# Four-batch sixteen-head attention with coherence gating and output projection

A Trainium2 kernel in raw Bass, and a series of changes to it. Each change is traced through the code, then its result is given.

The kernel handles four batches of 512 tokens in 128 steps; in each step the tensor engine forms one pair of score tiles, ACT exponentiates them into `probs`, and later matmuls weigh the values into `o_ps`. Query and key rows are split into high and low parts, written to a DRAM scratch and read back by the sync queue into `stack`, where a further row carries the negated score maxima. Most projections, maxima, transposes and output tiles run as jobs at the steps of `JOB_AT`, each in one of three PSUM banks given by `JOB_BANK`. Five engine programs run side by side, and explicit semaphore counts order every exchange between them.

## The inputs

The reference program's inputs, by name, type and shape:

~~~text
x: float32 [4, 512, 256]
cond_256: float32 [4, 64]
L0_cond_Wqkv: float32 [768, 256]
L0_cond_bqkv: float32 [768]
L0_cond_Wout: float32 [256, 256]
L0_cond_bout: float32 [256]
L0_cond_Wc1: float32 [256, 320]
L0_cond_bc1: float32 [256]
L0_cond_Wc2: float32 [16, 256]
L0_cond_bc2: float32 [16]
L0_cond_We1: float32 [256, 64]
L0_cond_be1: float32 [256]
L0_cond_We2: float32 [256, 256]
L0_cond_be2: float32 [256]
L0_cond_ln_g: float32 [256]
L0_cond_ln_b: float32 [256]
L1_cond_q_right: float32 [4, 64]
L1_cond_spectral_gate: float32 [1, 1, 1, 64]
~~~

## The kernel

This version passes the check below. Parts that the changes do not touch are left out, as marked.

~~~python
from contextlib import ExitStack
import concourse.bass as bass
from concourse import mybir
ALU = mybir.AluOpType
ACT = mybir.ActivationFunctionType
AX_X = mybir.AxisListType.X
F32 = mybir.dt.float32
F32R = mybir.dt.float32r
P = 128
B, S, E = 4, 512, 256
H, HD, CD = 16, 16, 64
KT = E // P
IT = S // P
HG = 4
G = H // HG
GF = HG * HD
VW = 32
FI = 0.3 * 0.7
COH_EPS = 1e-8
LN_EPS = 1e-5
SCALE = float(HD) ** -0.5
TERMS = 3
MAX_ROW = TERMS * HD
HALF = P // 2
PAIRS = H // 2
K_LO, Q_LO = 0, 2
PER = G * IT * 2
GS = IT * 2
STEPS = B * PER
RING = 6
SMAX = 3
def pair_of(s):
    b, r = divmod(s, PER)
    return b, r // GS, s % IT, r % GS // IT
def step_of(b, g, j, pp):
    return PER * b + GS * g + IT * pp + j
def av_step(n):
    return GS * (n // IT) + IT + 1 + n % IT
AHEAD = 6
FIRST_TILES = (2, 0, 0, 1, 1, 2, 1, 2, 1, 1, 2, 1, 2, 2, 0)
LEAD = AHEAD + sum(FIRST_TILES) - len(FIRST_TILES)
GP = 2
BP = G * GP
WARM = 4
FIRST, MIDDLE, LAST = range(3)
TILE_PLACES = {0: (FIRST, LAST), 5: (FIRST, LAST), 6: (MIDDLE,), 7: (FIRST, LAST), 8: (LAST,), 10: (FIRST, LAST),
               11: (LAST,), 12: (MIDDLE, LAST), 13: (MIDDLE, LAST)}
def smax_at(s):
    if s < len(FIRST_TILES):
        u = AHEAD + sum(FIRST_TILES[:s])
        return range(u, u + FIRST_TILES[s])
    return range(s + LEAD, min(s + LEAD + 1, STEPS))
def smax_of(u):
    b, r = divmod(u, PER)
    return b, r // GS, r % GS // IT, r % IT
JOB_STEP = {"q0": 1 - PER, "k0": 4 - PER, "q1": 9 - PER, "k1": 12 - PER, "v0": 17 - PER, "v1": 20 - PER,
            "coh0": 25 - PER, "coh1": 28 - PER, **{f"max{r}": IT * r - 5 for r in range(BP)},
            "tokens0": 11, "tokens1": 19, "tokens2": 27, "tokens3": PER + 3, "back0": 27, "back1": PER + 11,
            "out0": PER + 18, "out1": PER + 26, "out2": PER + 34, "out3": PER + 42}
JOB_STEP_OF = {0: {"q0": -4, "k0": -3, "q1": -2, "k1": -1, "cond": -1, "v0": 0, "max1": 1, "v1": 1, "coh0": 2,
                   "coh1": 3, "max2": 6, "z": 5, "amap0": 6, "max3": 9, "amap1": 10, "max4": 12, "field_pre": 13,
                   "field_pair": 21, "field_logits": 24, "back0": 35},
               1: {"q0": 10 - PER, "k0": 12 - PER, "q1": 17 - PER, "k1": 18 - PER, "v0": 20 - PER, "coh0": 25 - PER,
                   "v1": 26 - PER, "coh1": 28 - PER},
               B - 2: {"back1": PER + 9, "out0": PER + 12, "out1": PER + 17, "out2": PER + 18, "out3": PER + 20},
               B - 1: {"back0": 22}}
FIRST_JOBS = ("v0", "v1", "coh0", "coh1")
RANK = ["cond", *(f"max{r}" for r in range(BP)), "tokens0", "tokens1", "tokens2", "tokens3", "back0", "back1", "z",
        "field_pre", "amap0", "amap1", "field_pair", "field_logits", "out0", "out1", "out2", "out3",
        "q0", "k0", "q1", "k1", "v0", "v1", "coh0", "coh1"]
BANK_OF = {("cond", 0): 2, ("k0", 0): 1, ("k1", 0): 1, ("v1", 0): 2, ("coh1", 0): 1,
           ("z", 0): 1, ("field_pre", 0): 1, ("max2", 0): 1, ("max3", 0): 0, ("max4", 0): 1, ("amap1", 0): 1, ("field_pair", 0): 1, ("field_logits", 0): 1,
           ("k1", 1): 1, ("v1", 1): 1, ("back1", B - 1): 0}
def with_maxima(b):
    return {"zT": 3, "field": 6} if b == 0 else {"z": 2, "zT": 3, "field": 6}
def job_steps():
    when = {}
    for b in range(B):
        for name, t in {**JOB_STEP, **JOB_STEP_OF.get(b, {})}.items():
            if not (b == 0 and name == "max0") and not (b == B - 1 and name.startswith("out")):
                when[name, b] = PER * b + t
    return when
JOB_AT = job_steps()
def job_rank(job):
    return JOB_AT[job], job[0] not in FIRST_JOBS or job[1] > 0, RANK.index(job[0])
JOB_ORDER = sorted(JOB_AT, key=job_rank)
LAST_OUT = STEPS - GS + 1
LAST_OUT_STEPS = {LAST_OUT + i: i for i in range(IT)}
WIDE = STEPS - LEAD + 2
def job_bank(job):
    name = job[0].rstrip("01234567")
    if name == "max":
        return BANK_OF.get(job, int(job[0][-1]) % 2)
    return BANK_OF.get(job, {"tokens": 2, "back": 1, "out": 1}.get(name, 0))
def job_banks():
    bank, before, last = {}, {}, {0: None, 1: None, 2: None}
    for job in JOB_ORDER:
        k = job_bank(job)
        bank[job], before[job], last[k] = k, last[k], job
    return bank, before, last[1]
JOB_BANK, JOB_BEFORE, LAST_IN_1 = job_banks()
X_HIGH = {7: [(1, 0)], 8: [(1, 1)], **{PER * (b - 2) + 14 + 4 * k: [(b, k)] for b in range(2, B) for k in range(KT)}}
def filled_before(job):
    return sum(JOB_BANK[other] == JOB_BANK[job] for other in JOB_ORDER[:JOB_ORDER.index(job)])
def st_pair(s):
    return 1 if s >= WIDE and (s - WIDE) % 2 else 0
def st_before(s):
    return s - 2 if s >= WIDE + 1 else s - 1
ROW_BV, ROW_BOUT, ROW_END = 0, 256, 512
FROW_BE2, FROW_LNG, FROW_LNB, FROW_END = 0, 256, 512, 768
COL_BQK, COL_BC1, COL_BE1, COL_LOW, COL_BC2, COL_DIR, COL_DIR_LOW, COL_END = 0, 4, 6, 8, 10, 11, 15, 19
W64_E1, W64_C1, W64_COND, W64_QR, W64_GATE, W64_QUAT, W64_SIGN, W64_END = 0, 256, 512, 516, 520, 521, 553, 585
LEFT = [[(1, 0), (-1, 1), (-1, 2), (-1, 3)], [(1, 1), (1, 0), (-1, 3), (1, 2)],
        [(1, 2), (1, 3), (1, 0), (-1, 1)], [(1, 3), (-1, 2), (1, 1), (1, 0)]]
RIGHT = [[(1, 0), (1, 1), (1, 2), (1, 3)], [(-1, 1), (1, 0), (-1, 3), (1, 2)],
         [(-1, 2), (1, 3), (1, 0), (-1, 1)], [(-1, 3), (-1, 2), (1, 1), (1, 0)]]
def wait(eng, sem, value):
    if value > 0:
        eng.wait_ge(sem, value)
def build(nc, x, xT, wqkT, wvcT, wdir, wc2T, we2T, woutT, w64, rows, frows, cols, pe_table, identity, ones, out):
    with ExitStack() as ctx:
        def sb(name, shape, dt=F32):
            return ctx.enter_context(nc.sbuf_tensor(name, shape, dt))
        def sem(name):
            return ctx.enter_context(nc.semaphore(name))
# ... lines 126 to 130 left out
        wf = sb("wf", [P, KT, E])
        wc2 = sb("wc2", [P, KT, VW])
        c64 = sb("c64", [CD, W64_END])
        row = sb("row", [P, ROW_END])
# ... lines 135 to 152 left out
        max_rows = sb("max_rows", [2 * IT, P], F32R)
        warm = sb("warm", [P, E])
        probs = sb("probs", [P, RING, 2, S])
        v_new = sb("v_new", [P, IT, E])
# ... lines 157 to 185 left out
        def rows_of(b, n):
            if (b, n) == (0, 1):
                return second_f, second_hi, second_lo
            return qk_f[:, :, :], qk_hi[:, :, :], qk_lo[:, :, :]
        w_dir = y[:, 0].rearrange("p i e -> p (i e)").rearrange("p (n a k m) -> p n a k m", n=2, a=2, k=KT)
        smax_all = ctx.enter_context(nc.psum_tensor("smax_ps", [P, SMAX, S], F32))
        st_all = ctx.enter_context(nc.psum_tensor("st_ps", [P, 2, S], F32))
        o_ps = ctx.enter_context(nc.psum_tensor("o_ps", [P, S], F32))
        job_ps = [ctx.enter_context(nc.psum_tensor(f"job_ps{i}", [P, S], F32)) for i in range(2)] + [o_ps]
        def st_banks(s):
            return smax_all[:, 1:3] if st_pair(s) else st_all[:, :, :]
        def direct_bank(pp, side):
            return ((st_all[:, 0], st_all[:, 1]), (o_ps[:, :], st_all[:, 0]))[pp][side]
        def last_out_bank(i):
            return smax_all[:, 0] if i < 2 else job_ps[1][:, :]
        scratch = nc.dram_tensor("qk_scratch", (2, 2, TERMS, P, S), F32, kind="Internal").ap()
        fa_rows = nc.dram_tensor("fa_rows", (B, S), F32, kind="Internal").ap()
        ones_copy = nc.dram_tensor("ones_copy", (1, (PAIRS - GP) * S), F32, kind="Internal").ap()
        ld_col, ld_wqk, ld_wvc, ld_w64, ld_row = map(
            sem, ("ld_col", "ld_wqk", "ld_wvc", "ld_w64", "ld_row"))
        ld_frow = sem("ld_frow")
        ld_we2, ld_wc2, ld_ident, ld_pe, ld_wo = map(sem, ("ld_we2", "ld_wc2", "ld_ident", "ld_pe", "ld_wo"))
        ld_ones = sem("ld_ones")
        ld_wdir = [sem(f"ld_wdir{pp}") for pp in range(2)]
        ld_x, ld_tok = sem("ld_x"), sem("ld_tok")
        ld_x_first = [sem(f"ld_x_first{k}") for k in range(KT)]
        maxA_filled = sem("maxA_filled")
        w_hi_done, w_lo_done, x_hi_done, x_lo_done = map(sem, ("w_hi_done", "w_lo_done", "x_hi_done", "x_lo_done"))
        dir_filled, dir_hi_done, dir_lo_done = map(sem, ("dir_filled", "dir_hi_done", "dir_lo_done"))
        job_filled = [sem(f"job_filled{i}") for i in range(3)]
        qk_f_done, qk_hi_done, qk_lo_done, qk_written = map(
            sem, ("qk_f_done", "qk_hi_done", "qk_lo_done", "qk_written"))
        stack_loaded = [sem(f"stack_loaded{g}") for g in range(G)]
        ones_filled, warm_set = sem("ones_filled"), sem("warm_set")
        smax_filled, smax_reduced = sem("smax_filled"), sem("smax_reduced")
        max_rows_done, max_loaded = sem("max_rows_done"), sem("max_loaded")
        st_filled, exp_done, av_done, o_raw_done = map(sem, ("st_filled", "exp_done", "av_done", "o_raw_done"))
        v_new_done, v_ready, v_blank = sem("v_new_done"), sem("v_ready"), sem("v_blank")
        v_pairs_done, v_sum_done = sem("v_pairs_done"), sem("v_sum_done")
        h_ready, zs_done, ez_done, coh_done = map(sem, ("h_ready", "zs_done", "ez_done", "coh_done"))
        last_out_filled = sem("last_out_filled")
        norm_step, fvec_done, oT_ready = sem("norm_step"), sem("fvec_done"), sem("oT_ready")
        y_done, out_ready = sem("y_done"), sem("out_ready")
        out_stored = [sem(f"out_stored{n}") for n in range(2)]
        pool_step = sem("pool_step")
        map_spread, amap_done, wf_done = sem("map_spread"), sem("amap_done"), sem("wf_done")
        hE_done, fld_done, fpair_done, frecip_done = map(sem, ("hE_done", "fld_done", "fpair_done", "frecip_done"))
        fdev_done, fsq_done = sem("fdev_done"), sem("fsq_done")
        fpairT_done, fmax_done, fexp_done, fatt_done = map(
            sem, ("fpairT_done", "fmax_done", "fexp_done", "fatt_done"))
        fa_written, fa_loaded = sem("fa_written"), sem("fa_loaded")
        QK = ("q0", "k0", "q1", "k1")
        def read_out(job, b):
            n = int(job[-1]) if job[-1].isdigit() else 0
            if job in QK:
                return qk_f_done, 4 * b + QK.index(job) + 1
            for beside, r in with_maxima(b).items():
                if job == f"max{r}":
                    return {"z": zs_done, "zT": ez_done, "field": fvec_done}[beside], b + 1
            return {
                "v": (v_new_done, 2 * b + n + 1), "max": (max_rows_done, BP * b + n + 1),
                "coh": (h_ready, KT * b + n + 1), "z": (zs_done, b + 1),
                "tokens": (norm_step, 3 * (G * b + n) + 3), "back": (oT_ready, KT * b + n + 1),
                "out": (out_ready, IT * b + n + 1), "cond": (hE_done, 4), "field_pre": (fld_done, 1),
                "amap": (amap_done, n + 1), "field_pair": (fpairT_done, 1), "field_logits": (fexp_done, 1),
            }[job.rstrip("01234567")]
        def job_due(job, b, s):
            return JOB_AT.get((job, b)) == s
        def filled(eng, job, b):
            eng.wait_ge(job_filled[JOB_BANK[job, b]], filled_before((job, b)) + 1)
            return job_ps[JOB_BANK[job, b]]
        def maxima_to_stack(eng, p):
            eng.dma_start(stack[MAX_ROW::HALF, 0, p % BP, :].bitcast(F32).rearrange("a (i p) -> a i p", p=P),
                          max_rows[:, :].bitcast(F32)).then_inc(max_loaded, 16)
        block = ctx.enter_context(nc.Block())
        @block.sync
        def _(sp):
            sp.dma_start(w_dir[:, 0], wdir[0]).then_inc(ld_wdir[0], 16)
            sp.dma_start(col[:, :], cols).then_inc(ld_col, 16)
            sp.dma_start(w_dir[:, 1], wdir[1]).then_inc(ld_wdir[1], 16)
            sp.dma_start(ident[:, :], identity).then_inc(ld_ident, 16)
            sp.dma_start(ones_copy, ones).then_inc(ld_ones, 16)
            sp.dma_start(w_raw[:, :, 2 * E:4 * E],
                         wvcT.rearrange("(k p) n -> p k n", p=P)).then_inc(ld_wvc, 16)
            sp.dma_start(c64[:, :], w64).then_inc(ld_w64, 16)
            sp.dma_start(wc2[:, :, :], wc2T.rearrange("(k p) n -> p k n", p=P)).then_inc(ld_wc2, 16)
            sp.dma_start(row[:, :], rows.to_broadcast([P, ROW_END])).then_inc(ld_row, 16)
            sp.wait_ge(ld_ones, 16)
            for a in range(2):
                at = a * HALF + MAX_ROW
                sp.dma_start(stack[at:at + 1, 1, GP:PAIRS].bitcast(F32),
                             ones_copy.rearrange("o (n s) -> o n s", s=S)).then_inc(ones_filled, 16)
            def load_x(b):
                wait(sp, x_lo_done, b)
                if b == 1:
                    sp.wait_ge(dir_filled, 4)
                sp.dma_start(x_raw[:, :, :],
                             xT.rearrange("(k p) (b s) -> b p k s", p=P, b=B)[b]).then_inc(ld_x, 16)
            def load_tokens(b):
                wait(sp, y_done, b)
                sp.dma_start(x_tok[:, :, :], x.rearrange("b (i p) e -> b p i e", p=P)[b]).then_inc(ld_tok, 16)
            def write_hi(b, n, side):
                if b:
                    for g in (2 * n, 2 * n + 1):
                        wait(sp, stack_loaded[g], 32 * (b if g else b - 1))
                sp.wait_ge(qk_hi_done, 4 * b + 2 * n + side + 1)
                dst = scratch[n, side].rearrange("t p s -> p t s")
                dst = dst[:, 1:3] if side else dst[:, 0:2]
                sp.dma_start(dst, rows_of(b, n)[1][:, side].bitcast(F32).unsqueeze(1).to_broadcast([P, 2, S])
                             ).then_inc(qk_written, 16)
            def write_lo(b, n, side):
                sp.wait_ge(qk_lo_done, 4 * b + 2 * n + side + 1)
                sp.dma_start(scratch[n, side, K_LO if side else Q_LO],
                             rows_of(b, n)[2][:, side].bitcast(F32)).then_inc(qk_written, 16)
            def read_stack(b, g):
                wait(sp, st_filled, 2 * (PER * (b - 1) + GS * (g + 1)) if b else 0)
                sp.wait_ge(qk_written, 64 * (2 * b + g // 2 + 1))
                for a in range(2):
                    first = g % 2 * HG + 2 * a
                    src = scratch[g // 2].rearrange("a t (r h) s -> (t r) a h s", h=P // HD)
                    sp.dma_start(stack[a * HALF:a * HALF + MAX_ROW, :, 2 * g:2 * g + 2, :].bitcast(F32),
                                 src[:, :, first:first + 2, :]).then_inc(stack_loaded[g], 16)
            def load_maxima(p):
                sp.wait_ge(max_rows_done, p + 1)
                wait(sp, st_filled, 2 * IT * (p - BP + 1))
                maxima_to_stack(sp, p)
            def load_field(b):
                wait(sp, oT_ready, KT * b)
                sp.dma_start(fa_now[:, :], fa_rows[b:b + 1].to_broadcast([P, S])).then_inc(fa_loaded, 16)
            def store(b, half):
                sp.wait_ge(out_ready, IT * b + 2 * half + 2)
                dst = out.rearrange("b (i p) e -> b p i e", p=P)[b]
                sp.dma_start(dst[:, 2 * half:2 * half + 2, :],
                             y[:, b % 2, 2 * half:2 * half + 2, :]).then_inc(out_stored[b % 2], 16)
            for side in range(2):
                write_hi(0, 0, side)
                write_lo(0, 0, side)
            read_stack(0, 1)
            for side in range(2):
                write_hi(0, 1, side)
                write_lo(0, 1, side)
            sp.wait_ge(max_loaded, 16 * 2)
            read_stack(0, 2)
            load_x(1)
            sp.dma_start(we2[:, :, :], we2T.rearrange("(k p) n -> p k n", p=P)).then_inc(ld_we2, 16)
            sp.dma_start(frow[:, :], frows.to_broadcast([B, FROW_END])).then_inc(ld_frow, 16)
            load_maxima(2)
            read_stack(0, 3)
            sp.dma_start(wo[:, :, :], woutT.rearrange("(k p) n -> p k n", p=P)).then_inc(ld_wo, 16)
            sp.dma_start(pe_tab[:, :], pe_table).then_inc(ld_pe, 16)
            load_maxima(3)
            load_tokens(0)
            load_maxima(4)
            load_x(2)
            write_hi(1, 0, 0)
            write_lo(1, 0, 0)
            write_hi(1, 0, 1)
            write_lo(1, 0, 1)
            load_maxima(5)
            read_stack(1, 0)
            read_stack(1, 1)
            load_maxima(6)
# ... lines 348 to 358 left out
            for b in range(1, B):
# ... lines 360 to 362 left out
                if b + 2 < B:
                    load_x(b + 2)
                load_maxima(BP * b + 2)
                if more:
# ... lines 367 to 393 left out
                else:
                    load_maxima(BP * b + 8)
            for half in range(2):
                store(B - 1, half)
            for n in range(2):
                sp.wait_ge(out_stored[n], 16 * B)
        @block.gpsimd
        def _(pool):
            count = [0]
            def chain(ins):
                ins.then_inc(pool_step, 1)
                count[0] += 1
                pool.wait_ge(pool_step, count[0])
            def w_low(n, c0, c1):
                pool.wait_ge(w_hi_done, n + 1)
                nc.gpsimd.tensor_tensor(w_lo[:, :, c0:c1], w_raw[:, :, c0:c1], w_hi[:, :, c0:c1].bitcast(F32),
                                        ALU.subtract).then_inc(w_lo_done, 1)
            def x_low(b):
                pool.wait_ge(x_hi_done, 2 * b + 2)
                nc.gpsimd.tensor_tensor(x_lo[:, b % 2], x_raw[:, :, :], x_hi[:, b % 2].bitcast(F32),
                                        ALU.subtract).then_inc(x_lo_done, 1)
            def qk_high(b, n, side):
                qk_f_of, qk_hi_of, _ = rows_of(b, n)
                pool.wait_ge(qk_f_done, 4 * b + 2 * n + side + 1)
                pool.wait_ge(qk_written, 64 * (2 * b + n))
                nc.gpsimd.tensor_copy(qk_hi_of[:, side, :], qk_f_of[:, side, :]).then_inc(qk_hi_done, 1)
# ... lines 420 to 447 left out
            def y_bias(b):
                pool.wait_ge(ld_tok, 16 * (b + 1))
                chain(nc.gpsimd.tensor_tensor(x_tok[:, :, :], x_tok[:, :, :],
                                              row[:, ROW_BOUT:ROW_BOUT + E].unsqueeze(1).to_broadcast([P, IT, E]),
                                              ALU.add))
            def y_product(b, k):
                if k == 0:
                    wait(pool, out_stored[b % 2], 32 * (b // 2))
                dst, a, s = y_parts(y[:, b % 2], tmp, x_tok[:, :, :], IT)[k]
                chain(nc.gpsimd.tensor_tensor(dst, a, s, ALU.mult))
# ... lines 458 to 506 left out
            def qk_split(b, n, side):
                qk_high(b, n, side)
                qk_low(b, n, side)
            wf_parts = y_parts(wf[:, :, :], tmp[:, 0:KT], wo[:, :, :], KT)
            def wf_product(k):
                chain(nc.gpsimd.tensor_tensor(*wf_parts[k], ALU.mult))
            def wf_sum():
                return nc.gpsimd.tensor_tensor(wf[:, :, :], wf[:, :, :], tmp[:, 0:KT], ALU.add)
# ... lines 515 to 570 left out
        def _(act):
            def x_high(b):
                for k in range(KT):
                    act.wait_ge(ld_x_first[k], 16)
                nc.scalar.activation(x_hi[:, b % 2], x_raw[:, :, :], ACT.Copy).then_inc(x_hi_done, 2)
            def x_high_half(b, k):
                act.wait_ge(ld_x, 16 * b)
                wait(act, h_ready, KT * (b - 1))
                wait(act, v_new_done, 2 * (b - 1))
                nc.scalar.activation(x_hi[:, b % 2, k], x_raw[:, k], ACT.Copy).then_inc(x_hi_done, 1)
            def w_high(loaded, value, c0, c1):
                act.wait_ge(loaded, value)
                nc.scalar.activation(w_hi[:, :, c0:c1], w_raw[:, :, c0:c1], ACT.Copy).then_inc(w_hi_done, 1)
# ... lines 584 to 602 left out
            def max_row(b, r):
# ... lines 604 to 607 left out
                else:
                    ps = filled(act, f"max{r}", b)
                wait(act, max_loaded, 16 * p)
                nc.scalar.activation(max_rows[:, :], ps[0:2 * IT, 0:P], ACT.Copy, scale=-1.0).then_inc(max_rows_done, 1)
                for beside, at in with_maxima(b).items():
# ... lines 613 to 620 left out
            def coherence_rows(b, ps):
                nc.scalar.activation(zs[:, :], ps, ACT.Identity,
                                     bias=col[:, COL_BC2:COL_BC2 + 1]).then_inc(zs_done, 1)
            def field_sums(b, ps):
                wait(act, oT_ready, KT * b)
                nc.scalar.activation(fvec[:, :], ps[:, 0:KT], ACT.Copy).then_inc(fvec_done, 1)
            def coherence_exp(b, ps):
                wait(act, coh_done, b)
                z4 = ps.rearrange("p (i w) -> p i w", w=VW)
                nc.scalar.activation(ez[:, :, :], z4[:, :, 0:H], ACT.Exp, scale=-1.0).then_inc(ez_done, 1)
            def attention_out(b, g):
                act.wait_ge(av_done, IT * (G * b + g + 1))
                wait(act, norm_step, 3 * (G * b + g))
                nc.scalar.activation(o_raw[:, :], o_ps[:, :], ACT.Copy).then_inc(o_raw_done, 1)
            def map_rows(n):
                ps = filled(act, f"amap{n}", 0)
                nc.scalar.activation(amap[:, 2 * n:2 * n + 2].rearrange("p c k d -> p (c k d)"), ps[:, :],
                                     ACT.Copy).then_inc(amap_done, 1)
            def field_rows():
                ps = filled(act, "field_pre", 0)
                nc.scalar.activation(fld[:, 0, :], ps[0:B, 0:E], ACT.Copy, accum_out=fstat[:, 0:1]).then_inc(fld_done, 1)
            def field_squares():
                act.wait_ge(fdev_done, 1)
                nc.scalar.activation(fld[:, 2, :], fld[:, 1, :], ACT.Square, accum_out=fstat[:, 2:3]).then_inc(fsq_done, 1)
            def field_turned():
                ps = filled(act, "field_pair", 0)
                nc.scalar.activation(fpairT[:, :], ps[:, 0:B], ACT.Copy).then_inc(fpairT_done, 1)
            def field_exp():
                ps = filled(act, "field_logits", 0)
                act.wait_ge(fmax_done, 1)
                nc.scalar.activation(fexp[:, :], ps[0:B, :], ACT.Exp, bias=fstat[:, 5:6],
                                     accum_out=fstat[:, 6:7]).then_inc(fexp_done, 1)
            def exponentials(s):
# ... lines 654 to 657 left out
                nc.scalar.activation(probs[:, s % RING].rearrange("p a s -> p (a s)"),
                                     st_banks(s).rearrange("p a s -> p (a s)"), ACT.Exp,
                                     scale=SCALE).then_inc(exp_done, 1)
            def read_small(s):
                for b in range(B):
# ... lines 663 to 691 left out
            act.dma_start(w_raw[:, :, 0:2 * E], wqkT.rearrange("(k p) n -> p k n", p=P)).then_inc(ld_wqk, 16)
            act.wait_ge(warm_set, 1)
            nc.scalar.activation(zs[0:1, 0:1], warm[0:1, 0:1], ACT.Exp)
            x_high(0)
# ... lines 696 to 726 left out
        def _(dve):
            def direct_low(pp, side):
# ... lines 729 to 731 left out
                nc.vector.scalar_tensor_tensor(out=stack[:, side, pp, :], in0=ps,
                                               scalar=col[:, COL_DIR + n:COL_DIR + n + 1],
                                               in1=stack[:, side, pp, :].bitcast(F32),
                                               op0=ALU.add, op1=ALU.subtract).then_inc(dir_lo_done, 1)
            def values(b, half):
                ps = filled(dve, f"v{half}", b)
                if half == 0:
# ... lines 739 to 745 left out
            def coherence(b):
                dve.wait_ge(ez_done, b + 1)
                nc.vector.tensor_scalar(coh[:, :, :], ez[:, :, :], COH_EPS / (1.0 - FI), (1.0 + COH_EPS) / (1.0 - FI),
                                        ALU.mult, ALU.add).then_inc(coh_done, 1)
# ... lines 750 to 769 left out
            def output(b, i):
                ps = filled(dve, f"out{i}", b)
                if i == 0:
                    dve.wait_ge(y_done, b + 1)
                nc.vector.tensor_tensor(y[:, b % 2, i, :], ps[:, 0:E], y[:, b % 2, i, :], ALU.add).then_inc(out_ready, 1)
            def last_output(half):
                dve.wait_ge(last_out_filled, half + 1)
                dve.wait_ge(y_done, B)
                dst = y[:, (B - 1) % 2, 2 * half:2 * half + 2, :]
                nc.vector.tensor_tensor(dst, last_out_bank(2 * half).rearrange("p (i e) -> p i e", i=2), dst,
                                        ALU.add).then_inc(out_ready, 2)
            def reduce_scores(u):
                b, g, pp, i = smax_of(u)
# ... lines 783 to 796 left out
            def read_jobs(s):
                for b in range(B):
# ... lines 799 to 806 left out
                    if job_due("field_logits", b, s):
                        ps = filled(dve, "field_logits", 0)
                        nc.vector.tensor_reduce(fstat[:, 5:6], ps[0:B, :], AX_X, ALU.max,
                                                negate=True).then_inc(fmax_done, 1)
                    for i in range(IT):
                        if job_due(f"out{i}", b, s):
                            output(b, i)
                    for half in range(2):
                        if job_due(f"v{half}", b, s):
                            values(b, half)
            nc.vector.memset(warm[:, :], 1.0).then_inc(warm_set, 1)
            dve.wait_ge(x_hi_done, 2)
            nc.vector.tensor_tensor(x_lo[:, 0], x_raw[:, :, :], x_hi[:, 0].bitcast(F32),
# ... lines 820 to 842 left out
        def _(pe):
# ... lines 844 to 880 left out
            def direct(pp, side, k):
                if k == 0:
                    pe.wait_ge(ld_wdir[pp], 16)
                    wait(pe, dir_lo_done, 1 if pp and side else 0)
                if pp == side == 0:
                    pe.wait_ge(ld_x_first[k], 16)
                ins = nc.tensor.matmul(direct_bank(pp, side), w_dir[:, pp, side, k], x_raw[:, k, :], start=(k == 0),
                                       stop=(k == KT - 1))
                if k == KT - 1:
                    ins.then_inc(dir_filled, 1)
            def coherence_rows(b, ps):
                pe.wait_ge(h_ready, KT * (b + 1))
                if b == 0:
                    pe.wait_ge(ld_wc2, 16)
                for k in range(KT):
                    for i in range(IT):
# ... lines 897 to 899 left out
            def coherence_turned(b, ps):
                pe.wait_ge(zs_done, b + 1)
                return nc.tensor.transpose(ps, zs[:, :], ident[:, :])
# ... lines 903 to 922 left out
            def by_tokens(b, g):
                ps, done = claim(f"tokens{g}", b)
                pe.wait_ge(o_raw_done, G * b + g + 1)
                for i in range(IT):
                    ins = nc.tensor.transpose(ps[:, i * P:(i + 1) * P], o_raw[:, i * P:(i + 1) * P], ident[:, :])
                ins.then_inc(done, 1)
            def by_features(b, blk):
                ps, done = claim(f"back{blk}", b)
                pe.wait_ge(norm_step, 3 * (G * b + 2 * blk + 2))
                for i in range(IT):
                    ins = nc.tensor.transpose(ps[:, i * P:(i + 1) * P], o_tok[:, i, blk * P:(blk + 1) * P], ident[:, :])
                ins.then_inc(done, 1)
# ... lines 935 to 943 left out
            def last_output(i, k):
                if k == 0 and i == 0:
                    pe.wait_ge(oT_ready, KT * (B - 1) + 1)
                    pe.wait_ge(smax_reduced, 2 * STEPS)
                if k == 0 and i == 2:
                    pe.wait_ge(*read_out(*LAST_IN_1))
                if k == 1 and i == 0:
                    pe.wait_ge(oT_ready, KT * B)
                at = i % 2 * E
                ins = nc.tensor.matmul(last_out_bank(i)[:, at:at + E], oT[:, (B - 1) % 2, k, i * P:(i + 1) * P], wf[:, k, :],
                                       start=(k == 0 and i % 2 == 0), stop=(k == 1 and i % 2 == 1))
                if k == 1 and i % 2 == 1:
                    ins.then_inc(last_out_filled, 1)
            def conditions():
                ps, done = claim("cond", 0)
                pe.wait_ge(ld_w64, 16)
                for n, c0 in enumerate((W64_C1, W64_C1 + P, W64_E1, W64_E1 + P)):
                    ins = nc.tensor.matmul(ps[:, n * B:(n + 1) * B], c64[:, c0:c0 + P], c64[:, W64_COND:W64_COND + B],
                                           start=True, stop=True)
                ins.then_inc(done, 1)
            def map_rows(n):
                ps, done = claim(f"amap{n}", 0)
                pe.wait_ge(map_spread, 1)
                nc.tensor.matmul(ps[:, :], n_ones[:, :], prod[0:CD, 2 * n:2 * n + 2].rearrange("d c k e -> d (c k e)"),
                                 start=True, stop=True).then_inc(done, 1)
            def field_rows():
                ps, done = claim("field_pre", 0)
# ... lines 971 to 973 left out
                for k in range(KT):
                    nc.tensor.matmul(ps[0:B, 0:E], hE[:, k, :], we2[:, k, :], start=(k == 0), stop=False)
                ins = nc.tensor.matmul(ps[0:B, 0:E], n_ones[0:1, 0:B], frow[0:1, FROW_BE2:FROW_BE2 + E], start=False,
                                       stop=True)
                ins.then_inc(done, 1)
            def field_turned():
                ps, done = claim("field_pair", 0)
                pe.wait_ge(fpair_done, 1)
                nc.tensor.transpose(ps[:, 0:B], fpair[:, :], ident[0:B, 0:B]).then_inc(done, 1)
            def field_logits():
                ps, done = claim("field_logits", 0)
                pe.wait_ge(fpairT_done, 1)
                pe.wait_ge(ld_pe, 16)
                nc.tensor.matmul(ps[0:B, :], fpairT[:, :], pe_tab[:, :], start=True, stop=True).then_inc(done, 1)
            def scores_for_max(u):
                b, g, pp, i = smax_of(u)
                if b == 0 and g == 0:
                    pe.wait_ge(dir_lo_done, 2 * (pp + 1))
                elif u % GS == 0:
                    pe.wait_ge(stack_loaded[g], 32 * (b + 1 if g else b))
                wait(pe, smax_reduced, 2 * u + 2 - SMAX)
                for a in range(2):
                    at = a * HALF
                    nc.tensor.matmul(smax_all[:, (2 * u + a) % SMAX], stack[at:at + MAX_ROW, 0, 2 * g + pp, i * P:(i + 1) * P],
                                     stack[at:at + MAX_ROW, 1, 2 * g + pp, :],
                                     start=True, stop=True).then_inc(smax_filled, 1)
            def scores(s):
                b, g, j, pp = pair_of(s)
                if j == 0:
                    pe.wait_ge(max_loaded, 16 * (s // IT + 1))
                if s == GS:
                    pe.wait_ge(ones_filled, 32)
                wait(pe, exp_done, st_before(s) + 1)
                if s == WIDE + 1:
                    pe.wait_ge(smax_reduced, 2 * STEPS)
                banks = st_banks(s)
                if s == 0:
                    pe.wait_ge(dir_lo_done, 4)
                for a in range(2):
                    at = a * HALF
                    nc.tensor.matmul(banks[:, a], stack[at:at + MAX_ROW + 1, 1, 2 * g + pp, j * P:(j + 1) * P],
                                     stack[at:at + MAX_ROW + 1, 0, 2 * g + pp, :],
                                     start=True, stop=True).then_inc(st_filled, 1)
            def weigh_values(n):
                b, g, j = n // (G * IT), n // IT % G, n % IT
                pe.wait_ge(exp_done, step_of(b, g, j, 1) + 1)
                if j == 0:
                    if n == 0:
                        pe.wait_ge(v_blank, 2)
                        pe.wait_ge(*read_out("v1", 0))
                    pe.wait_ge(v_ready, G * b + g + 1)
                    wait(pe, norm_step, 3 * (G * b + g))
                for h in range(HG):
                    a, pp = divmod(h, 2)
                    ins = nc.tensor.matmul(o_ps[h * VW:(h + 1) * VW, :], vals[:, j, HG * g + h, :],
                                           probs[:, step_of(b, g, j, pp) % RING, a, :], start=(j == 0),
                                           stop=(j == IT - 1))
                ins.then_inc(av_done, 1)
            def first_jobs(s):
                for job in ("v0", "v1", "coh0", "coh1"):
                    if job_due(job, 0, s):
                        project(job, 0)
# ... lines 1036 to 1057 left out
                        map_rows(n)
                if job_due("field_pair", 0, s):
                    field_turned()
                if job_due("field_logits", 0, s):
                    field_logits()
                for b in range(B):
                    for i in range(IT):
                        if job_due(f"out{i}", b, s):
                            output(b, i)
                for b in range(1, B):
                    for job in QK + ("v0", "v1", "coh0", "coh1"):
                        if job_due(job, b, s):
                            project(job, b)
            def tiles_at(s, place):
                places = TILE_PLACES.get(s, (FIRST,))
                for n, u in enumerate(smax_at(s)):
                    if places[n] == place:
                        scores_for_max(u)
            def stay_warm(times):
                pe.wait_ge(exp_done, STEPS)
                for _ in range(times):
                    nc.tensor.matmul(st_all[:, 0, 0:P], warm[:, 0:P], warm[:, 0:P], start=True, stop=True)
            pe.wait_ge(warm_set, 1)
            for _ in range(WARM):
                nc.tensor.matmul(o_ps[:, 0:E], warm[:, 0:P], warm[:, :], start=True, stop=True)
            direct(0, 0, 0)
            direct(0, 0, 1)
            direct(0, 1, 0)
            direct(0, 1, 1)
            direct(1, 0, 0)
            direct(1, 0, 1)
            scores_for_max(0)
            project("q0", 0, range(2 * KT))
            scores_for_max(1)
            project("k0", 0, range(2 * KT))
            scores_for_max(2)
            project("q0", 0, range(2 * KT, 3 * KT))
            project("k0", 0, range(2 * KT, 3 * KT))
            scores_for_max(3)
            direct(1, 1, 0)
            direct(1, 1, 1)
            maxima_rows(0, 0)
            project("q1", 0)
            scores_for_max(4)
            project("k1", 0)
            scores_for_max(5)
            conditions()
            for s in range(STEPS):
                scores(s)
                tiles_at(s, FIRST)
                for n in range(B * G * IT):
                    if av_step(n) == s:
                        weigh_values(n)
                tiles_at(s, MIDDLE)
                jobs(s)
                tiles_at(s, LAST)
                if s in LAST_OUT_STEPS:
                    last_output(LAST_OUT_STEPS[s], 0)
            weigh_values(B * G * IT - 1)
            stay_warm(1)
            by_tokens(B - 1, G - 1)
            stay_warm(2)
            by_features(B - 1, 1)
            stay_warm(1)
            for i in range(IT):
                last_output(i, 1)
def kernel(x, cond_256, L0_cond_Wqkv, L0_cond_bqkv, L0_cond_Wout, L0_cond_bout, L0_cond_Wc1, L0_cond_bc1,
           L0_cond_Wc2, L0_cond_bc2, L0_cond_We1, L0_cond_be1, L0_cond_We2, L0_cond_be2, L0_cond_ln_g,
           L0_cond_ln_b, L1_cond_q_right, L1_cond_spectral_gate):
    import numpy as np
    import concourse.bacc as bacc
    from concourse.bass_utils import run_bass_kernel_spmd
    f = lambda a: np.asarray(a)
    inv = np.float32(10000.0) ** (np.arange(0, E, 2, dtype=np.float32) / np.float32(E))
    table = np.sin(np.arange(S, dtype=np.float32)[None, :] / inv[:, None]).astype(np.float32)
    zeros = lambda *shape: np.zeros(shape, np.float32)
    parts, signs = zeros(CD, 2, 4, 4), zeros(CD, 2, 4, 4)
    q_left, q_right = f(cond_256).reshape(4, CD), f(L1_cond_q_right).reshape(4, CD)
    for k in range(4):
        for c in range(4):
            signs[:, 0, k, c], n = LEFT[c][k]
            parts[:, 0, k, c] = q_left[n]
            signs[:, 1, k, c], n = RIGHT[k][c]
            parts[:, 1, k, c] = q_right[n]
    w64 = np.concatenate([f(L0_cond_We1).T, f(L0_cond_Wc1)[:, E:].T, q_left.T, q_right.T,
                          f(L1_cond_spectral_gate).reshape(CD, 1), parts.reshape(CD, 32), signs.reshape(CD, 32)],
                         axis=1)
    by_part = lambda a: a.reshape(4, P // HD, HD, -1).transpose(0, 2, 1, 3).reshape(2 * E, -1)
    wqkv, bqkv = f(L0_cond_Wqkv), f(L0_cond_bqkv)
    def direct(a):
        a = a[:2 * E].reshape(2, H, HD, -1)
        placed = zeros(2, 2, 2, HALF, a.shape[-1])
        for half in range(2):
            for t in range(TERMS):
                for pp in range(2):
                    placed[pp, :, half, t * HD:(t + 1) * HD] = a[:, 2 * half + pp]
        return placed.reshape(2, 2, P, -1)
    direct_bias = direct(bqkv).reshape(2, 2, 2, HALF)
    direct_bias[:, 1, :, MAX_ROW] = 1.0
    is_low = zeros(2, 2, HALF)
    is_low[0, :, Q_LO * HD:(Q_LO + 1) * HD] = is_low[1, :, K_LO * HD:(K_LO + 1) * HD] = 1.0
    low_bias = np.where(is_low > 0, direct_bias, np.float32(0)).reshape(4, P)
    direct_bias, low = direct_bias.reshape(4, P), is_low.reshape(2, P)
    rows = np.concatenate([bqkv[2 * E:], f(L0_cond_bout)])[None, :]
    frows = np.concatenate([f(L0_cond_be2), f(L0_cond_ln_g), f(L0_cond_ln_b)])[None, :]
    bc2, wc2 = zeros(IT, VW), zeros(VW, E)
    bc2[:, :H], wc2[:H] = f(L0_cond_bc2), f(L0_cond_Wc2)
    cols = np.concatenate([by_part(bqkv[:2 * E]).reshape(4, P), f(L0_cond_bc1).reshape(2, P),
                           f(L0_cond_be1).reshape(2, P), low, bc2.reshape(1, P), direct_bias, low_bias]).T
    arrays = {
        "x": f(x), "xT": f(x).reshape(B * S, E).T,
        "wqkT": by_part(wqkv[:2 * E]).T, "wvcT": np.concatenate([wqkv[2 * E:], f(L0_cond_Wc1)[:, :E]]).T,
        "wdir": direct(wqkv).reshape(2, 2, P, KT, P).transpose(0, 4, 1, 3, 2), "wc2T": wc2.T, "we2T": f(L0_cond_We2).T, "woutT": f(L0_cond_Wout).T, "w64": w64,
        "rows": rows, "frows": frows, "cols": cols, "pe_table": table, "identity": np.eye(P, dtype=np.float32),
        "ones": np.ones((1, (PAIRS - GP) * S), np.float32),
    }
    arrays = {name: np.ascontiguousarray(a) for name, a in arrays.items()}
    nc = bacc.Bacc("TRN2", target_bir_lowering=False, num_devices=1)
    aps = [nc.dram_tensor(name, a.shape, F32, kind="ExternalInput").ap() for name, a in arrays.items()]
    out = nc.dram_tensor("out", (B, S, E), F32, kind="ExternalOutput").ap()
    build(nc, *aps, out)
    return run_bass_kernel_spmd(nc, [arrays], core_ids=[0]).results[0]["out"]
~~~

## The check

Each version is built for the chip and then run in the instruction-level simulator with its race detector on. The run must end, and the outputs must be finite and agree with the reference within bounds. A version can fail by a data race (a PSUM bank conflict among them), a semaphore race, a deadlock, NaN or inf, wrong values, a read of memory that it has not written, or a refusal by the build. The simulator fills memory that was never written with NaN and refuses most reads of bytes that still belong to an earlier tile.

## Change 1, to the kernel above

~~~diff
--- before.py
+++ after.py
@@ -41,7 +41,6 @@
 LEAD = AHEAD + sum(FIRST_TILES) - len(FIRST_TILES)
 GP = 2
 BP = G * GP
-WARM = 4
 FIRST, MIDDLE, LAST = range(3)
 TILE_PLACES = {0: (FIRST, LAST), 5: (FIRST, LAST), 6: (MIDDLE,), 7: (FIRST, LAST), 8: (LAST,), 10: (FIRST, LAST),
                11: (LAST,), 12: (MIDDLE, LAST), 13: (MIDDLE, LAST)}
@@ -99,7 +98,7 @@
         bank[job], before[job], last[k] = k, last[k], job
     return bank, before, last[1]
 JOB_BANK, JOB_BEFORE, LAST_IN_1 = job_banks()
-X_HIGH = {7: [(1, 0)], 8: [(1, 1)], **{PER * (b - 2) + 14 + 4 * k: [(b, k)] for b in range(2, B) for k in range(KT)}}
+X_HIGH = {5: [(1, 0)], 6: [(1, 1)], **{PER * (b - 2) + 14 + 4 * k: [(b, k)] for b in range(2, B) for k in range(KT)}}
 def filled_before(job):
     return sum(JOB_BANK[other] == JOB_BANK[job] for other in JOB_ORDER[:JOB_ORDER.index(job)])
 def st_pair(s):
@@ -268,7 +267,6 @@
             sp.dma_start(w_raw[:, :, 2 * E:4 * E],
                          wvcT.rearrange("(k p) n -> p k n", p=P)).then_inc(ld_wvc, 16)
             sp.dma_start(c64[:, :], w64).then_inc(ld_w64, 16)
-            sp.dma_start(wc2[:, :, :], wc2T.rearrange("(k p) n -> p k n", p=P)).then_inc(ld_wc2, 16)
             sp.dma_start(row[:, :], rows.to_broadcast([P, ROW_END])).then_inc(ld_row, 16)
             sp.wait_ge(ld_ones, 16)
             for a in range(2):
@@ -324,9 +322,9 @@
             for side in range(2):
                 write_hi(0, 1, side)
                 write_lo(0, 1, side)
-            sp.wait_ge(max_loaded, 16 * 2)
+            load_x(1)
+            sp.dma_start(wc2[:, :, :], wc2T.rearrange("(k p) n -> p k n", p=P)).then_inc(ld_wc2, 16)
             read_stack(0, 2)
-            load_x(1)
             sp.dma_start(we2[:, :, :], we2T.rearrange("(k p) n -> p k n", p=P)).then_inc(ld_we2, 16)
             sp.dma_start(frow[:, :], frows.to_broadcast([B, FROW_END])).then_inc(ld_frow, 16)
             load_maxima(2)
@@ -1073,13 +1071,6 @@
                 for n, u in enumerate(smax_at(s)):
                     if places[n] == place:
                         scores_for_max(u)
-            def stay_warm(times):
-                pe.wait_ge(exp_done, STEPS)
-                for _ in range(times):
-                    nc.tensor.matmul(st_all[:, 0, 0:P], warm[:, 0:P], warm[:, 0:P], start=True, stop=True)
-            pe.wait_ge(warm_set, 1)
-            for _ in range(WARM):
-                nc.tensor.matmul(o_ps[:, 0:E], warm[:, 0:P], warm[:, :], start=True, stop=True)
             direct(0, 0, 0)
             direct(0, 0, 1)
             direct(0, 1, 0)
@@ -1114,11 +1105,8 @@
                 if s in LAST_OUT_STEPS:
                     last_output(LAST_OUT_STEPS[s], 0)
             weigh_values(B * G * IT - 1)
-            stay_warm(1)
             by_tokens(B - 1, G - 1)
-            stay_warm(2)
             by_features(B - 1, 1)
-            stay_warm(1)
             for i in range(IT):
                 last_output(i, 1)
 def kernel(x, cond_256, L0_cond_Wqkv, L0_cond_bqkv, L0_cond_Wout, L0_cond_bout, L0_cond_Wc1, L0_cond_bc1,
~~~

The change drops the `WARM` and `stay_warm` matmuls with their waits, moves batch 1's `x_high_half` calls to steps 5 and 6, removes the sync wait on `max_loaded`, and reorders the `wc2` and `load_x(1)` loads. Two things are to be checked: whether every wait ahead of `load_x(1)` can be met before ACT blocks on `ld_x`, and whether remaining waits order the tensor engine's PSUM writes without `warm_set` and `stay_warm`.

Ahead of `load_x(1)` the sync queue holds the constant loads, `sp.wait_ge(ld_ones, 16)`, eight `write_hi`/`write_lo` transfers and `read_stack(0, 1)`. The writes need `qk_hi_done` and `qk_lo_done` up to 4, from q0, k0, q1 and k1, due at steps -4 to -1; `read_stack(0, 1)` needs `qk_written` at 64, four transfers of 16. `load_x(1)` adds `x_lo_done` at 1 and `dir_filled` at 4, complete with `direct(1, 1, 1)` before step 0. ACT first waits for `ld_x` in step 5, so no circle forms. The one `wc2` transfer follows `load_x(1)` and gives `coherence_rows` its 16. `load_maxima(2)` still follows 32 on `max_loaded`, through `wait(act, max_loaded, 16 * p)` ahead of `max_rows_done` 3.

The prologue matmuls wrote `o_ps[:, 0:E]`, which `direct(1, 0, 0)` overwrites with `start=True`; `direct(0, 0, 0)` has its own waits on `ld_wdir[0]` and `ld_x_first[0]`. ACT keeps its `warm_set` wait. At the end `weigh_values(63)` itself waits for `exp_done` at 127 + 1 = `STEPS`, and `by_tokens` waits for `o_raw_done` at 16.

Verdict: it passes the check.

Result: the version passed the check.

## Change 2, on top of change 1

~~~diff
--- before.py
+++ after.py
@@ -267,6 +267,7 @@
             sp.dma_start(w_raw[:, :, 2 * E:4 * E],
                          wvcT.rearrange("(k p) n -> p k n", p=P)).then_inc(ld_wvc, 16)
             sp.dma_start(c64[:, :], w64).then_inc(ld_w64, 16)
+            sp.dma_start(wc2[:, :, :], wc2T.rearrange("(k p) n -> p k n", p=P)).then_inc(ld_wc2, 16)
             sp.dma_start(row[:, :], rows.to_broadcast([P, ROW_END])).then_inc(ld_row, 16)
             sp.wait_ge(ld_ones, 16)
             for a in range(2):
~~~

The change adds a `dma_start` of `wc2T` into `wc2`, incrementing `ld_wc2`, between the `c64` and `row` loads, while the existing one after `load_x(1)` stays. Two things are to be checked: whether every write to `wc2` has landed when `coherence_rows` reads it after waiting for `ld_wc2` at 16, and whether the two transfers into `wc2` are ordered with each other.

`wc2` now has two writers on the sync queue, one between the `c64` and `row` loads and one behind `load_x(1)`. Each carries `.then_inc(ld_wc2, 16)`, so the semaphore ends at 32. The reader, `coherence_rows`, waits `pe.wait_ge(ld_wc2, 16)` for `b == 0`; its other wait, `h_ready` at KT * 1 = 2, speaks of batch 0's hidden rows and of neither transfer. The early transfer alone can bring the count to 16. The tensor engine then passes and reads `wc2` while the later transfer may still be writing the same bytes. No printed line waits for 32, so nothing orders that second write before the read: a data race on `wc2`.

Between the two `dma_start` lines the sync engine never waits on `ld_wc2`. The Trainium skill's page on DMA says that one queue starts descriptors in order without ordering their writes, so their place on one queue does not by itself order the two transfers. Both copy the same `wc2T`, so their landing order cannot change the contents, and a read after one full copy would get right values.

Verdict: it fails with a data race.

Result: the version failed with a data race.

~~~text
RaceCondition: Single-core race (core 0)
READ(wc2) without proper synchronization with prior op WRITE(wc2) that updates ld_wc2 to 32, but this READ only waited on ld_wc2 >= 16. The prior op is SDMA packets on HWDGE queue of SP (qSPDynamicHW) engines 0,1,2,3,4,5,6,7,8,9,10,11,12,13,14,15 (#22 on engine 0).
Prior Instruction I-86 :  SP DMACopy out=[dt.float32@wc2_set:[[64, 128], [32, 2], [1, 32]]] in=[dt.float32@wc2T_set:[[32, 128], [4096, 2], [1, 32]]] queue=qSPDynamicHW mode=Copy oob_is_err=True cce_op=AluOpType.bypass single_packet=False ant_dge_precooked=True  update:S[ld_wc2]+=16
[cut]
~~~

## Change 3, to the kernel above

~~~diff
--- before.py
+++ after.py
@@ -99,7 +99,7 @@
         bank[job], before[job], last[k] = k, last[k], job
     return bank, before, last[1]
 JOB_BANK, JOB_BEFORE, LAST_IN_1 = job_banks()
-X_HIGH = {7: [(1, 0)], 8: [(1, 1)], **{PER * (b - 2) + 14 + 4 * k: [(b, k)] for b in range(2, B) for k in range(KT)}}
+X_HIGH = {5: [(1, 0)], 6: [(1, 1)], **{PER * (b - 2) + 14 + 4 * k: [(b, k)] for b in range(2, B) for k in range(KT)}}
 def filled_before(job):
     return sum(JOB_BANK[other] == JOB_BANK[job] for other in JOB_ORDER[:JOB_ORDER.index(job)])
 def st_pair(s):
~~~

The change moves batch 1's two entries in `X_HIGH` from steps 7 and 8 to steps 5 and 6. Two things are to be checked: whether `load_x(1)`, queued behind the `max_loaded` wait and `read_stack(0, 2)`, can complete without any ACT instruction placed after the `ld_x` wait, and whether the earlier writes to `x_hi[:, 1]` follow every access to the bytes they replace.

In front of `load_x(1)` stands `sp.wait_ge(max_loaded, 16 * 2)`. The tensor engine's `scores(4)` has j = 0 and waits for 16 * (4 // 4 + 1) = 32 on the same semaphore, and `exponentials(4)` reads the banks that `scores(4)` fills. ACT thus gets through step 4 only with those 32 present, and max1 is due at step 1. `read_stack(0, 2)` needs `qk_written` at 128, eight transfers of 16 from q0, k0, q1 and k1, due at steps -4 to -1; its `st_filled` wait is 0 for b = 0. `load_x(1)` itself needs `x_lo_done` at 1 and `dir_filled` at 4, both from before the loop. None of this stands behind ACT's wait in step 5.

`x_high(0)` fills `x_hi[:, 0]`; batch 1 takes `x_hi[:, 1]` as its first user. Its guards `KT * (b - 1)` and `2 * (b - 1)` are 0, because no earlier batch used that half. The source is ordered by `ld_x` at 16, first raised by `load_x(1)`. Steps 5 and 6 bring `x_hi_done` to 3 and 4, the count `x_low(1)` awaits, and batch 2 follows at 14 and 18.

Verdict: it passes the check.

Result: the version passed the check.
